# A change to a kernel

A Trainium2 kernel in raw Bass. Each change is traced through the code before it is run; then its result is given, and at the end why.

## The inputs

From the reference program:

~~~python
kernel_name = 'mk_cond_seq_d2_seqx_r2_3e1bd3'
~~~

The reference program's inputs, by name, type and shape:

~~~text
x: float32 [16, 512, 512]
itok_B_34_63: int32 [16]
fside_Bx16xSxS_0: float32 [16, 16, 512, 512]
condB_theta: float32 [16]
condB_phi: float32 [16]
mask_Bx1xSxS_bk0: bool [16, 1, 512, 512]
L0_cond_W_ada: float32 [512, 1024]
L0_cond_b_ada: float32 [1024]
L0_cond_Wq: float32 [512, 512]
L0_cond_bq: float32 [512]
L0_cond_Wk: float32 [512, 512]
L0_cond_bk: float32 [512]
L0_cond_Wv: float32 [512, 512]
L0_cond_bv: float32 [512]
L0_cond_Wo: float32 [512, 512]
L0_cond_bo: float32 [512]
L0_cond_W1: float32 [512, 2048]
L0_cond_b1: float32 [2048]
L0_cond_W2: float32 [2048, 512]
L0_cond_b2: float32 [512]
L0_cond_g2: float32 [512]
L0_cond_beta2: float32 [512]
~~~

## The kernel

This version passes the check below. Parts that the changes do not touch are left out, as marked.

~~~python
import math
from contextlib import ExitStack
import numpy as np
import concourse.bass as bass
from concourse import mybir
from concourse.alu_op_type import AluOpType as ALU
F32 = mybir.dt.float32
F32R = mybir.dt.float32r
BF16 = mybir.dt.bfloat16
I32 = mybir.dt.int32
U8 = mybir.dt.uint8
ACT = mybir.ActivationFunctionType
P = 128
EPS = 1e-5
SIGMOID_RATE = 1.702
# ... lines 16 to 22 left out
class Tally:
    def __init__(self, sem, per, unit=1):
        self.sem, self.per, self.unit = sem, per, unit
    def at(self, batch, index):
        return (batch + 1) * (self.per * self.unit) + (index + 1) * self.unit
    def wait(self, eng, batch, index):
        eng.wait_ge(self.sem, self.at(batch, index))
    def credit(self, eng, events):
        eng.sem_inc(self.sem, events * self.unit)
def layer_program(nc, x, steps, bias, theta, phi, mask, W_ada, b_ada, Wq, bq, Wk, bk, Wv, bv, Wo, bo,
                  W1, b1, W2, b2, g2, beta2, freqs, out):
    B, S, D = x.shape
    H = bias.shape[1]
    F = W1.shape[1]
    NT, NC = S // P, D // P
# ... lines 38 to 41 left out
    with ExitStack() as whole:
        def keep(name, shape, dt=F32):
            return whole.enter_context(nc.sbuf_tensor(name, shape, dt))
        ident = keep("ident", [P, P])
        mod = keep("mod", [P, 2, NC, B])
        rot = keep("rot", [P, 6, B])
        half_pow = keep("half_pow", [P, NT])
        with ExitStack() as stage:
            attention_stage(nc, stage, x, steps, bias, theta, phi, mask, W_ada, b_ada, (Wq, Wk, Wv), (bq, bk, bv),
                            freqs, ident, mod, rot, half_pow, ctx_dram, normal_dram)
        with ExitStack() as stage:
# ... lines 53 to 59 stand in the diff
    NE = 2 * NC
    HALF = NC // 2
    QSCALE = 1.0 / math.sqrt(32)
    PI_BELOW = 3.1415925
    with ExitStack() as local:
        def sb(name, shape, dt=F32):
            return local.enter_context(nc.sbuf_tensor(name, shape, dt))
        def sem(name):
            return local.enter_context(nc.semaphore(name))
# ... lines 69 to 76 left out
        ti = sb("ti", [P, B], I32)
# ... lines 78 to 81 left out
        ps = local.enter_context(nc.psum_tensor("ps_setup", [P, 512], F32))
# ... lines 83 to 85 left out
        with nc.Block() as block:
            @block.sync
            def _(sp):
                sp.dma_start(ti[:, :], steps.unsqueeze(0).broadcast_to([P, B])).then_inc(small_in, 16)
                sp.dma_start(fr[:, :], freqs.rearrange("(c p) -> p c", p=P), allow_slow_non_contiguous=True)\
                    .then_inc(small_in, 16)
                for n, angle in enumerate((theta, phi)):
                    for half in range(2):
                        sp.dma_start(ang[:, half * NA + HALF + n, :], angle.unsqueeze(0).broadcast_to([P, B]))\
                            .then_inc(small_in, 16)
                sp.dma_start(wada[:, :, :], W_ada.rearrange("(c p) d -> p c d", p=P)).then_inc(wada_in, 16)
                sp.dma_start(bada[:, :], b_ada.rearrange("(c p) -> p c", p=P), allow_slow_non_contiguous=True)\
                    .then_inc(late_in, 16)
                for n in range(2):
# ... lines 100 to 106 stand in the diff
            def _(pool):
                pool.memset(ident[:, :], 0.0).then_inc(pooled, 1)
                pool.memset(half_pow[:, :], -0.5).then_inc(pooled, 1)
                pool.wait_ge(pooled, 2)
                pool.affine_select(out=ident[:, :], in_=ident[:, :], compare_op=ALU.not_equal, fill=1.0, base=0,
                                   pattern=[[-1, P]], channel_multiplier=1).then_inc(pooled, 1)
            @block.vector
            def _(dve):
                dve.wait_ge(small_in, 16 * 6)
                dve.tensor_copy(tf[:, :], ti[:, :]).then_inc(made, 1)
                dve.wait_ge(made, 1)
                dve.tensor_scalar(tq[:, :], tf[:, :], 1.0 / NUM_STEPS, None, ALU.mult).then_inc(made, 1)
                dve.wait_ge(made, 2)
                dve.scalar_tensor_tensor(tr[:, :], tq[:, :], -64.0, tf[:, :], ALU.mult, ALU.add).then_inc(made, 1)
                dve.wait_ge(made, 3)
                dve.scalar_tensor_tensor(tr[:, :], tq[:, :], -32.0, tr[:, :], ALU.mult, ALU.add).then_inc(made, 1)
                dve.wait_ge(made, 4)
                dve.scalar_tensor_tensor(tr[:, :], tq[:, :], -4.0, tr[:, :], ALU.mult, ALU.add).then_inc(made, 1)
# ... lines 125 to 128 left out
                dve.tensor_scalar(tq[:, :], tq[:, :], RESCALE, None, ALU.mult).then_inc(made, 1)
# ... lines 130 to 140 left out
                dve.tensor_scalar(turns[:, :, :], turns[:, :, :], ROUND, None, ALU.add).then_inc(made, 1)
                dve.wait_ge(made, 14)
                dve.tensor_scalar(turns[:, :, :], turns[:, :, :], -ROUND, None, ALU.add).then_inc(made, 1)
# ... lines 144 to 148 left out
                dve.tensor_scalar(ang[:, NA:, :], ang[:, NA:, :], math.pi / 2, None, ALU.add).then_inc(made, 1)
# ... lines 150 to 158 left out
                dve.tensor_scalar(silu2[:, :, :], silu2[:, :, :], 0.5, None, ALU.mult).then_inc(made, 1)
# ... lines 160 to 165 left out
                dve.tensor_tensor(mod[:, :, :, :].rearrange("p a c b -> p (a c) b"),
                                  ps[:, 0:NE * B].rearrange("p (c b) -> p c b", b=B),
                                  bada[:, :].unsqueeze(2).broadcast_to([P, NE, B]), ALU.add).then_inc(made, 1)
                dve.tensor_scalar(rot[:, 4:6, :], rot[:, 0:2, :], -1.0, None, ALU.mult)
                dve.wait_ge(made, 25)
                dve.tensor_scalar(mod[:, 0, :, :], mod[:, 0, :, :], 1.0, None, ALU.add).then_inc(made, 1)
                dve.tensor_scalar(bqk[:, 0, :], bqk_in[:, 0, :], QSCALE, None, ALU.mult).then_inc(made, 1)
                dve.tensor_copy(bqk[:, 1, :], bqk_in[:, 1, :]).then_inc(made, 1)
            @block.scalar
            def _(act):
# ... lines 176 to 178 left out
                act.activation(trig_tanh[:, :, :], trig[:, :, :], ACT.Tanh, scale=0.5).then_inc(act_made, 1)
# ... lines 180 to 182 left out
                for n in range(3):
                    act.wait_ge(w_in[n], 16)
                    for c in range(NC):
                        act.activation(WH[n][:, c, :], wst[:, n, c, :], ACT.Copy).then_inc(scaled, 1)
            @block.tensor
            def _(pe):
# ... lines 189 to 196 left out
def attention_stage(nc, stage, x, steps, bias, theta, phi, mask, W_ada, b_ada, W_qkv, b_qkv, freqs, ident, mod, rot,
                    half_pow, ctx_dram, normal_dram):
    B, S, D = x.shape
    H = bias.shape[1]
    HD = D // H
    NT = S // P
    NC = D // P
    GH = P // HD
    NG = H // GH
    def sb(name, shape, dt=F32):
        return stage.enter_context(nc.sbuf_tensor(name, shape, dt))
    def sem(name):
        return stage.enter_context(nc.semaphore(name))
    WH = [sb(f"w{n}_hi", [P, NC, D], F32R) for n in "qkv"]
    WL = [sb(f"w{n}_lo", [P, NC, D], F32R) for n in "qkv"]
    bqk = sb("bqk", [P, 2, NG])
    xn = sb("xn", [P, NT, D])
    mask_raw = sb("mask_raw", [P, NT, S // 4], I32)
    x_in = Tally(sem("x_in"), 1, 16)
    mask_in = Tally(sem("mask_in"), 1, 16)
    def load_x(sp, b):
        sp.dma_start(xn[:, :, :], x[bass.ds(b, 1), :, :].rearrange("o (t p) d -> p (o t) d", p=P)).then_inc(x_in.sem, 16)
    def load_mask(sp, b):
# ... lines 220 to 250 stand in the diff
    NS = 3
    ps_score = bank("ps_score", NS)
    ps_probT = bank("ps_probT", 2)
    ps_ctx = bank("ps_ctx")
    ps_fill = bank("ps_fill", 2)
    dve_waited, pool_waited = sem("dve_waited"), sem("pool_waited")
    LEAD = 6
    TL = H * NT
    scored = Tally(sem("scored"), TL)
    maxed = Tally(sem("maxed"), TL)
    exped = Tally(sem("exped"), TL)
    turned = Tally(sem("turned"), TL)
    outT_act = Tally(sem("outT_act"), TL // 2)
    outT_dve = Tally(sem("outT_dve"), TL // 2)
    pv_done = Tally(sem("pv_done"), NG * NT)
# ... lines 266 to 280 stand in the diff
    vproj_done = Tally(sem("vproj_done"), NT)
    v_done = Tally(sem("v_done"), NT)
    rsum_done = Tally(sem("rsum_done"), NG)
    wide_done = Tally(sem("wide_done"), NG)
# ... lines 285 to 291 stand in the diff
                 for i in range(2)]
# ... lines 293 to 306 stand in the diff
              (52, 4, [("k", 5)]),
              (56, 4, [("q", 5)]),
              (60, 4, [("v", 5)])]
    order = []
    units = {}
    for first, n, fs in spread:
# ... lines 313 to 316 left out
        for k, unit in enumerate(todo):
            units.setdefault(first + k * n // len(todo), []).append(unit)
    stack_at = {}
    for g in range(2, NG + 2):
        for kind, first in (("k", STACK_K), ("q", STACK_Q)):
            for n in range(3 * GH):
                stack_at.setdefault(first[g - 2] + n // 2, []).append(((kind, g), n // 3, n % 3))
# ... lines 324 to 331 stand in the diff
    through = []
    for n in range(TL):
        through.append(("p", n))
        if n % (GH * NT) == NT:
            through.append(("r", n // (GH * NT)))
    place = {what: k for k, what in enumerate(through)}
    assert len(through) % 2 == 0
    def mode_of(b):
        return START if b < 0 else FIRST if b == 0 else MIDDLE if b < B - 1 else LAST
    def runs(mode, f):
        if mode in (FIRST, MIDDLE):
            return True
        ahead = f[0] == "x" or f[1] >= NG
        return ahead if mode == START else (not ahead if mode == LAST else False)
    def slots(mode):
        heads = range(3) if mode == END else range(H)
# ... lines 348 to 353 stand in the diff
            return (b, n // NT, n % NT) if mode in WHOLE else None
        return (b + 1, (n - TL) // NT, n % NT) if mode in AHEAD else None
    def probs(j, i):
        return prob_first[:, buffer_of[j], i, :] if i < NT // 2 else prob_last[:, j % 2, i - NT // 2, :]
    def probs_before(b, j, i):
        if i >= NT // 2:
            return (b, j - 2) if j >= 2 else (b - 1, j + H - 2)
# ... lines 361 to 366 stand in the diff
            if j % GH == 0:
                pv_done.wait(eng, b, NT * (j // GH) + i)
            copy(probT[:, j % GH, i, :], ps_probT[:, place["p", NT * j + i] % 2, :]).then_inc(done.sem, 1)
    def group_before(mode, b, g):
        if mode == START or (mode, g) == (FIRST, 0) or (mode == END and g > 0):
            return None
        return (b - 1, NG - 1) if g == 0 else (b, g - 1)
# ... lines 374 to 387 left out
    def wait_rows(eng, mode, b, f):
        kind, n = f
        if mode == START and n == NG:
            return
        prev, pb = (n - 1, b) if n > 2 else (NG + 1, b - 1)
        ahead, g, buf = group_of((kind, prev))
        for rows in (k_rows_in if kind == "k" else q_rows_in)[buf]:
            rows.wait(eng, *rows_event(pb + ahead, g))
    with nc.Block() as block:
        @block.sync
        def _(sp):
# ... lines 399 to 405 stand in the diff
                if (what, r) == (0, 0):
                    lo_done.wait(sp, b, qk_order.index(f))
                    if not started:
                        old = (b + ahead, g - 2) if g >= 2 else (b + ahead - 1, g + 2)
                        scored.wait(sp, old[0], GH * (old[1] + 1) * NT - 1)
                part = ((hi, hi, lo), (hi, lo, hi))[q][r][q]
                sp.dma_start(stacked[q][buf][HD * r:HD * (r + 1), what, :].bitcast(F32),
                             part[HD * what:HD * (what + 1), :].bitcast(F32))\
                    .then_inc((q_rows_in, k_rows_in)[q][buf][what].sem, 16)
            def body(mode, b):
                if mode == START:
                    for buf in range(2):
# ... lines 418 to 434 stand in the diff
                        if mode != END and runs(mode, f):
                            stack_rows(b, mode == START, f, h, r)
# ... lines 437 to 451 stand in the diff
                    if (j % GH, i) == (2, 0) and before is not None:
                        ctx_done.wait(sp, b, g)
                        cb, cg = before
                        sp.dma_start(ctx_dram[bass.ds(cb, 1), cg * P:(cg + 1) * P, :].rearrange("o p s -> p (o s)"),
                                     rsumT[:, :]).then_inc(ctx_out.sem, 16)
                if mode == END:
                    ctx_out.wait(sp, B, 0)
                    normal_out.wait(sp, B - 2, 0)
# ... lines 460 to 482 stand in the diff
                        split_x(-1, c)
                if mode in WHOLE:
                    mask_in.wait(pool, b - 1, 0)
                    masked.wait(pool, b - 1, TL // 2 - 1)
                    pool.sem_inc(pool_waited, 1)
                    pool.tensor_scalar(maskb[:, :, :], mask_raw[:, :, :].bitcast(U8), MASKED, 1.0, ALU.mult, ALU.mult)\
                        .then_inc(mask_ready.sem, 1)
# ... lines 490 to 506 stand in the diff
        def _(pe):
            def wait_turn_bank(mode, b, k):
                k -= 2
                while True:
                    if k < 0:
                        mode, b, k = mode_of(b - 1), b - 1, k + len(through)
                    kind, n = through[k]
                    if mode == START or kind == "p" and mode in WHOLE or kind == "r" and group_before(mode, b, n) is not None:
# ... lines 515 to 518 left out
                else:
                    rt_out.wait(pe, b, n)
            def wait_bank(mode, b, f):
                k = order.index(f) - 2
                if k < 0 and mode == START or k >= 0 and not runs(mode, order[k]):
                    return
# ... lines 525 to 530 stand in the diff
                else:
                    lo_done.wait(pe, ub, qk_order.index((kind, n)))
            def fill(mode, b, f, unit):
                kind, n = f
                ps = ps_fill[:, order.index(f) % 2, :]
                if unit == 0:
                    wait_bank(mode, b, f)
                if kind == "x":
                    if n == 0:
                        normed.wait(pe, b, NT - 1)
                    for t in range(NT):
                        mm = pe.transpose(ps[:, t * P:(t + 1) * P], xn[:, t, n * P:(n + 1) * P], ident[:, :])
                    mm.then_inc(xt_done.sem, 1)
                    return
                c, part = unit // 3, unit % 3
                if kind == "v":
                    cols = slice(n % NT * P, (n % NT + 1) * P)
                    left, right = (XH, XL, XH)[part][:, c, cols], (WH, WH, WL)[part][2][:, c, :]
                else:
# ... lines 550 to 558 stand in the diff
                    mm.then_inc(vproj_done.sem if kind == "v" else proj_done.sem, 1)
            def body(mode, b):
                if mode == START:
                    scored.credit(pe, TL)
                    turned.credit(pe, TL)
                    pv_done.credit(pe, NG * NT + NT)
                    proj_done.credit(pe, NG)
                    vproj_done.credit(pe, 2)
                    rt_done.credit(pe, NG + 1)
                for j, i in slots(mode):
                    g, h = j // GH, j % GH
                    before = group_before(mode, b, g)
                    if before is not None and h == 0:
                        pb, pg = before
                        ((outT_act if i % 2 == 0 else outT_dve)
                         .wait(pe, pb, 2 * (GH * pg + GH - 1) + i // 2))
                        if pg == 0:
                            v_done.wait(pe, *v_event(pb, i))
                        if i == 0:
                            ctx_done.wait(pe, b - 1 if g == 0 else b, NG - 1 if g == 0 else g - 1)
# ... lines 579 to 583 left out
                        mm.then_inc(pv_done.sem, 1)
                    t = score_tile(mode, b, j, i)
                    if t is not None:
# ... lines 587 to 589 left out
                        if n >= NS:
                            maxed.wait(pe, sb_, n - NS)
                        else:
                            maxed.wait(pe, sb_ - 1, TL - NS + n)
                        if si == 0:
                            q_rows_in[sg % 2][sj % GH].wait(pe, *rows_event(sb_, sg))
                            k_rows_in[sg % 2][sj % GH].wait(pe, *rows_event(sb_, sg))
                        pe.matmul(ps_score[:, (TL * sb_ + n) % NS, :], stacked[0][sg % 2][:, sj % GH, si * P:(si + 1) * P],
                                  stacked[1][sg % 2][:, sj % GH, :], start=True, stop=True).then_inc(scored.sem, 1)
# ... lines 599 to 610 left out
                    if h == 1 and i == 0 and before is not None:
                        wide_done.wait(pe, b, g)
# ... lines 613 to 617 left out
                        mm.then_inc(rt_done.sem, 1)
            batches(pe, body)
        @block.scalar
        def _(act):
            def body(mode, b):
                if mode == START:
                    exped.credit(act, TL)
# ... lines 625 to 637 stand in the diff
                        maxed.wait(act, tb, NT * tj + ti)
                        e = act.activation(probs(tj, ti), probs(tj, ti), ACT.Exp,
# ... lines 640 to 711 stand in the diff
                        copy_out(dve, 1, outT_dve, dve.tensor_copy, mode, b, j - 1, NT - 1)
                    elif mode != FIRST:
                        copy_out(dve, 1, outT_dve, dve.tensor_copy, MIDDLE if mode == END else mode, b - 1, H - 1, NT - 1)
                    t = score_tile(mode, b, j, i)
                    if t is not None:
                        tb, tj, ti = t
                        n = NT * tj + ti
                        scored.wait(dve, tb, n)
                        masked.wait(dve, tb, n // 2)
                        if ti % 2 == 0:
# ... lines 722 to 758 stand in the diff
                            dve.tensor_tensor(rsumT[:, :], ps_ctx[:, 0, :], rsumT[:, :], ALU.mult)\
                                .then_inc(ctx_done.sem, 1)
            batches(dve, body)
def load_ffn_block(nc, W1, b1, W2, b2, g2, beta2, Wo, bo, bv, W1H, W1L, W2H, W2L, wo, b1_all, b1_half, b2_rows,
                   ctx_dram, normal_dram, mod_dram, ident, mod, ctx, yr, mod_rows):
    D, F = W1.shape
    NC, NF = D // P, F // P
    with ExitStack() as local:
        def sb(name, shape, dt=F32):
            return local.enter_context(nc.sbuf_tensor(name, shape, dt))
        def sem(name):
            return local.enter_context(nc.semaphore(name))
# ... lines 771 to 778 left out
        ps = local.enter_context(nc.psum_tensor("ps_load", [P, NC, 512], F32))
# ... lines 780 to 790 left out
        with nc.Block() as block:
            @block.sync
            def _(sp):
                sp.dma_start(bo_rows[0:NB, :], bo.unsqueeze(0).broadcast_to([NB, D])).then_inc(bo_in, 16)
# ... lines 795 to 797 left out
                for c in range(NC):
                    if c == 1:
                        sp.dma_start(wo[:, :, :], Wo.rearrange("(c p) d -> p c d", p=P)).then_inc(rest_in, 16)
                    if c == 2:
                        sp.dma_start(b2_rows[:, :], b2.unsqueeze(0).broadcast_to([P, D])).then_inc(rest_in, 16)
# ... lines 803 to 821 left out
            def _(act):
                act.wait_ge(cols_in, 64)
                for c in range(NC):
                    act.wait_ge(w1_in[c], 16)
                    act.activation(W1H[:, c, :], w1[:, c, :], ACT.Copy, scale=g2_col[:, c:c + 1]).then_inc(w1_hi, 1)
                for f in range(NF):
# ... lines 828 to 830 left out
                    act.activation(W2H[:, f, :], w2[q % 2][:, f % Q, :], ACT.Copy).then_inc(w2_hi, 1)
            @block.vector
            def _(dve):
# ... lines 834 to 836 left out
                dve.tensor_tensor(bo_rows[0:NB, :], ps_first[0:NB, 1, :], bo_rows[0:NB, :], ALU.add).then_inc(bias_added, 1)
                dve.wait_ge(cols_in, 64)
                dve.tensor_copy(bv_wide, bv_col[:, :].unsqueeze(2).broadcast_to([P, NC, NB])).then_inc(bv_widened, 1)
# ... lines 840 to 868 left out
            def _(pool):
                for q in range(4):
                    if q == 1:
                        pool.wait_ge(first_in, 32)
                        for t in range(NC):
                            pool.tensor_tensor(yr[:, t, :], yr[:, t, :], mod_rows[:, 0, :], ALU.mult).then_inc(first_scaled, 1)
                            pool.wait_ge(first_scaled, t + 1)
                            pool.tensor_tensor(yr[:, t, :], yr[:, t, :], mod_rows[:, 1, :], ALU.add).then_inc(first_shifted, 1)
# ... lines 877 to 881 left out
            def _(pe):
# ... lines 883 to 910 left out
def ffn_stage(nc, stage, W1, b1, W2, b2, g2, beta2, Wo, bo, bv, ident, mod, rot, half_pow, ctx_dram, normal_dram, mod_dram, out):
    B, S, D = out.shape
    F = W1.shape[1]
    NT, NC, NF = S // P, D // P, F // P
    assert B % 2 == 0
    def sb(name, shape, dt=F32):
        return stage.enter_context(nc.sbuf_tensor(name, shape, dt))
    def sem(name):
        return stage.enter_context(nc.semaphore(name))
    W1H, W1L = (sb(f"w1_{n}", [P, NC, F], F32R) for n in ("hi", "lo"))
    W2H, W2L = (sb(f"w2_{n}", [P, NF, D], F32R) for n in ("hi", "lo"))
# ... lines 922 to 929 left out
    HH, HL = (sb(f"h_{n}", [P, NC, S], F32R) for n in ("hi", "lo"))
# ... lines 931 to 933 left out
    GHI, GLO = (sb(f"g_{n}", [P, 2, S], F32R) for n in ("hi", "lo"))
    turned_out = sb("turned_out", [P, 2, D // 4, 4])
    rot_now = sb("rot_now", [P, 6])
    stats = sb("stats2", [P, 6])
    mean_var = sb("mean_var2", [P, 2, 2])
    var_eps = sb("var_eps2", [P, 2])
    rstd = sb("rstd2", [P, 2])
# ... lines 941 to 943 left out
    dve_waited, pool_waited = sem("dve_waited2"), sem("pool_waited2")
# ... lines 945 to 954 left out
    pow_done = Tally(sem("pow_done2"), NT)
# ... lines 956 to 971 left out
    START, FIRST, MIDDLE, LAST, END = "start", "first", "middle", "last", "end"
    WHOLE = (FIRST, MIDDLE, LAST)
    AHEAD = (START, FIRST, MIDDLE)
# ... lines 975 to 987 left out
    with nc.Block() as block:
        @block.sync
        def _(sp):
            def body(mode, b, par):
# ... lines 992 to 998 left out
                if mode in (FIRST, MIDDLE):
                    shifted.wait(sp, b - 1, NT - 1)
                    sp.dma_start(mod_rows[:, :, :].rearrange("p a d -> p (a d)"),
                                 mod_dram[bass.ds(b + 1, 1), :].broadcast_to([P, 2 * D])).then_inc(rows_in.sem, 16)
# ... lines 1003 to 1014 left out
                if mode == END:
                    for s in range(2):
                        out_done[s].wait(sp, B, NT // 2 - 1)
            batches(sp, body)
        @block.tensor
        def _(pe):
# ... lines 1021 to 1077 left out
        def _(act):
            def body(mode, b, par):
# ... lines 1080 to 1082 left out
                for f in range(NF + LAG):
                    if mode in WHOLE and f < NF:
# ... lines 1085 to 1087 left out
                        act.activation(gate[:, :], ps_h[:, f % 2, :], ACT.Tanh, bias=b1_half[:, f:f + 1],
                                       scale=SIGMOID_RATE / 2).then_inc(tanh_done.sem, 1)
                    if mode in AHEAD and f in h_at:
                        for c in h_at[f]:
                            zT_done.wait(act, b, c)
                            act.activation(HH[:, c, :], ps_y[:, c % 2, :], ACT.Copy).then_inc(hh_done.sem, 1)
                    if mode in WHOLE and f < NF:
                        ffn2.wait(act, b if f >= 2 else b - 1, NT * ((f - 2) if f >= 2 else NF - 2 + f) + NT - 1)
                        g_done.wait(act, b, f)
                        act.activation(GHI[:, f % 2, :], g[:, :], ACT.Copy).then_inc(ghi_done.sem, 1)
            batches(act, body)
        @block.gpsimd
        def _(pool):
            def body(mode, b, par):
# ... lines 1102 to 1106 left out
                for f in range(NF + LAG):
                    if mode in (MIDDLE, LAST, END) and f < NT:
# ... lines 1109 to 1114 left out
                        pool.sem_inc(pool_waited, 1)
# ... lines 1116 to 1123 left out
                    if mode in (FIRST, MIDDLE) and f in scale_at:
# ... lines 1125 to 1128 left out
                        pool.tensor_tensor(yr[:, t, :], yr[:, t, :], mod_rows[:, 0, :], ALU.mult).then_inc(scaled.sem, 1)
# ... lines 1130 to 1139 left out
        def _(dve):
# ... lines 1141 to 1206 left out
def arrays_of(inputs):
# ... lines 1208 to 1211 left out
    half = arrays['x'].shape[2] // 2
# ... lines 1213 to 1226 left out
~~~

## The check

Each version is built for the chip and then run in the instruction-level simulator with its race detector on. The run must end, and the outputs must be finite and agree with the reference within bounds. A version can fail by a data race, a semaphore race, a deadlock, NaN or inf, wrong values, a read of memory that it has not written, or a refusal by the build. The simulator fills memory that was never written with NaN and refuses most reads of bytes that still belong to an earlier tile.

## Change 1, to the kernel above

~~~diff
--- before.py
+++ after.py
@@ -53,7 +53,7 @@
             ffn_stage(nc, stage, W1, b1, W2, b2, g2, beta2, Wo, bo, bv, ident, mod, rot, half_pow, ctx_dram, normal_dram,
                       mod_dram, out)
 def setup_block(nc, steps, theta, phi, W_ada, b_ada, W_qkv, b_qkv, freqs, ident, mod, rot, half_pow, WH, WL, bqk,
-                load_x, load_mask):
+                load_x):
     B = steps.shape[0]
     D = W_ada.shape[0]
     NC = D // P
@@ -100,7 +100,6 @@
                     sp.dma_start(bqk_in[:, n, :], b_qkv[n].rearrange("(c p) -> p c", p=P),
                                  allow_slow_non_contiguous=True).then_inc(late_in, 16)
                 load_x(sp, 0)
-                load_mask(sp, 0)
                 for n in range(3):
                     sp.dma_start(wst[:, n, :, :], W_qkv[n].rearrange("(c p) d -> p c d", p=P)).then_inc(w_in[n], 16)
             @block.gpsimd
@@ -220,31 +219,30 @@
         sp.dma_start(mask_raw[:, :, :], mask[bass.ds(b, 1), 0, :, :].rearrange("o (t p) k -> p (o t) k", p=P))\
             .then_inc(mask_in.sem, 16)
     setup_block(nc, steps, theta, phi, W_ada, b_ada, W_qkv, b_qkv, freqs, ident, mod, rot, half_pow, WH, WL, bqk,
-                load_x, load_mask)
-    xf = sb("xf", [P, 2, S])
+                load_x)
+    xf = [sb("xf", [P, S]), mask_raw[:, :, :].rearrange("p t k -> p (t k)").bitcast(F32)]
     XH = sb("x_hi", [P, NC, S], F32R)
     XL = sb("x_lo", [P, NC, S], F32R)
     hi = [sb(f"{n}_hi", [P, S], F32R) for n in "qk"]
     lo = [sb(f"{n}_lo", [P, S], F32R) for n in "qk"]
     stacked = [[sb(f"{n}_rows{i}", [3 * HD, GH, S], F32R) for i in range(2)] for n in "qk"]
-    VR = 6
+    VR = 5
     V = sb("v", [P, VR, D])
     prob_first = sb("prob_first", [P, 3, NT // 2, S])
     prob_last = sb("prob_last", [P, 2, NT // 2, S])
     buffer_of = [j % 3 for j in range(H - 1)] + [1]
     probT = sb("probT", [P, GH, NT, S])
-    biasm = sb("biasm", [P, 2, NT, S])
+    BR = 5
+    biasm = sb("biasm", [P, BR, 2, S])
     maskb = sb("maskb", [P, NT, S], BF16)
     negmax = sb("negmax", [P, 2, NT])
     sums = sb("sums", [P, 2, NT, GH])
-    neg_mean = sb("neg_mean", [P, NT])
     rsum_wide = sb("rsum_wide", [P, NT, GH, HD])
     rsumT = sb("rsumT", [P, S])
     stats = sb("stats", [P, NT, 6])
     mean_var = sb("mean_var", [P, NT, 2])
     var_eps = sb("var_eps", [P, NT])
     rstd = sb("rstd", [P, NT])
-    mod_now = sb("mod_now", [P, 2, NC])
     def bank(name, n=1):
         t = stage.enter_context(nc.psum_tensor(name, [P, n, 512], F32))
         return t
@@ -266,15 +264,14 @@
     masked = Tally(sem("masked"), TL // 2)
     mask_ready = Tally(sem("mask_ready"), 1)
     pow_done = Tally(sem("pow_done"), 1)
-    stats_done = Tally(sem("stats_done"), 1)
-    negated = Tally(sem("negated"), 1)
-    dve_step = sem("dve_step")
+    eps_added = Tally(sem("eps_added"), 1)
+    stats_made = Tally(sem("stats_made"), NT)
+    stats_done = Tally(sem("stats_done"), NT)
     normed = Tally(sem("normed"), NT)
     xt_done = Tally(sem("xt_done"), NC)
     xf_done = Tally(sem("xf_done"), NC)
     xh_done = Tally(sem("xh_done"), NC)
     xl_done = Tally(sem("xl_done"), NC)
-    mod_done = Tally(sem("mod_done"), 1)
     proj_done = Tally(sem("proj_done"), 2 * NG)
     hi_done = Tally(sem("hi_done"), 2 * NG)
     lo_done = Tally(sem("lo_done"), 2 * NG)
@@ -285,7 +282,7 @@
     rt_done = Tally(sem("rt_done"), NG)
     rt_out = Tally(sem("rt_out"), NG)
     ctx_done = Tally(sem("ctx_done"), NG)
-    bias_in = [Tally(sem(f"bias_in{s}"), TL // 8, 16) for s in range(4)]
+    bias_in = [sem(f"bias_in{s}") for s in range(BR)]
     q_rows_in = [[Tally(sem(f"q_rows_in{i}_{h}"), NG // 2, 16 * 3) for h in range(GH)]
                  for i in range(2)]
     k_rows_in = [[Tally(sem(f"k_rows_in{i}_{h}"), NG // 2, 16 * 3) for h in range(GH)]
@@ -293,14 +290,14 @@
     ctx_out = Tally(sem("ctx_out"), NG, 16)
     normal_out = Tally(sem("normal_out"), 1, 16)
     UNITS = 3 * NC
-    STACK_K, STACK_Q = (10, 26, 42, 58), (12, 30, 44, 62)
-    spread = [(0, 4, [("k", 2)]),
-              (4, 4, [("q", 2)]),
-              (8, 4, [("v", 2)]),
-              (12, 4, [("v", 3)]),
-              (20, 4, [("k", 3)]),
-              (24, 4, [("q", 3)]),
-              (28, 1, [("x", 0)]), (30, 1, [("x", 1)]), (31, 1, [("x", 2)]), (32, 1, [("x", 3)]),
+    STACK_K, STACK_Q = (10, 28, 42, 58), (12, 32, 46, 62)
+    spread = [(4, 3, [("k", 2)]),
+              (7, 3, [("q", 2)]),
+              (10, 3, [("v", 2)]),
+              (13, 3, [("v", 3)]),
+              (20, 5, [("k", 3)]),
+              (25, 5, [("q", 3)]),
+              (31, 1, [("x", 0)]), (33, 1, [("x", 1)]), (34, 1, [("x", 2)]), (35, 1, [("x", 3)]),
               (36, 4, [("k", 4)]),
               (40, 4, [("q", 4)]),
               (44, 4, [("v", 4)]),
@@ -324,8 +321,12 @@
     complete = {f: slot for slot in sorted(units) for f, _ in units[slot]}
     qk_order = [f for f in order if f[0] in "qk"]
     assert len(order) % 2 == 0 and len(qk_order) == 2 * NG
-    NORM_AT, SPLIT_AT = (14, 15, 16, 17), {20: (0,), 21: (1, 2), 22: (3,)}
-    STATS_AT, AGGR_AT, PICK_AT = (9, 10, 11, 12), 13, 27
+    HI_AT = {("k", 2): 7, ("q", 2): 9, ("k", 3): 25, ("q", 3): 30, ("k", 4): 39, ("q", 4): 43, ("k", 5): 55, ("q", 5): 59}
+    OUT_AT = {("k", 2): 9, ("q", 2): 11, ("v", 2): 13, ("v", 3): 16, ("k", 3): 27, ("q", 3): 31,
+              ("k", 4): 41, ("q", 4): 45, ("v", 4): 48, ("k", 5): 57, ("q", 5): 61, ("v", 5): 65}
+    NORM_AT, SPLIT_AT = (8, 9, 10, 11), {21: (0,), 22: (1, 2), 23: (3,)}
+    STORE_AT, LOAD_AT, MASK_AT = 24, 36, 44
+    STATS_AT, AGGR_AT = (43, 47, 51, 59), 62
     START, FIRST, MIDDLE, LAST, END = "start", "first", "middle", "last", "end"
     WHOLE = (FIRST, MIDDLE, LAST)
     AHEAD = (START, FIRST, MIDDLE)
@@ -348,6 +349,9 @@
         return [(j, i) for j in heads for i in range(NT)]
     def completed_at(mode, j, i):
         return [f for f in order if complete[f] == NT * j + i and runs(mode, f)]
+    def out_at(mode, b, slot):
+        found = [(b - 1, f) for f in order if OUT_AT.get(f) == TL + slot and b >= 0 and runs(mode_of(b - 1), f)]
+        return found + [(b, f) for f in order if OUT_AT.get(f) == slot and mode != END and runs(mode, f)]
     def score_tile(mode, b, j, i):
         n = NT * j + i + LEAD
         if n < TL:
@@ -361,6 +365,9 @@
         same = [k for k in range(H) if buffer_of[k] == buffer_of[j]]
         k = same.index(j)
         return (b, same[k - 1]) if k > 0 else (b - 1, same[-1])
+    def bias_place(b, u):
+        k = TL // 2 * b + u
+        return k % BR, k // BR + 1
     def copy_out(eng, parity, done, copy, mode, b, j, i):
         if mode in WHOLE and i % 2 == parity:
             turned.wait(eng, b, NT * j + i)
@@ -399,7 +406,8 @@
             def load_bias(b, u):
                 h, half = u // 2, u % 2
                 src = bias[bass.ds(b, 1), h, 2 * half * P:2 * (half + 1) * P, :].rearrange("o (t p) k -> p (o t) k", p=P)
-                sp.dma_start(biasm[:, h % 2, 2 * half:2 * half + 2, :], src).then_inc(bias_in[u % 4].sem, 16)
+                s, _ = bias_place(b, u)
+                sp.dma_start(biasm[:, s, :, :], src).then_inc(bias_in[s], 16)
             def stack_rows(b, started, f, what, r):
                 q = "qk".index(f[0])
                 ahead, g, buf = group_of(f)
@@ -418,17 +426,16 @@
                         for h in range(GH):
                             k_rows_in[buf][h].credit(sp, NG // 4)
                             q_rows_in[buf][h].credit(sp, NG // 4)
-                    for s in range(4):
-                        bias_in[s].credit(sp, TL // 8)
                     ctx_out.credit(sp, NG + 1)
-                    for u in range(4):
+                    for u in range(BR):
                         load_bias(0, u)
                 for j, i in slots(mode):
+                    slot = NT * j + i
                     t = score_tile(mode, b, j, i)
                     if t is not None and t[2] % 2 == 1:
-                        u = 2 * t[1] + t[2] // 2 + 4
+                        u = 2 * t[1] + t[2] // 2 + BR
                         nb, nu = (t[0], u) if u < 2 * H else (t[0] + 1, u - 2 * H)
-                        if not (mode == LAST and u >= 2 * H):
+                        if nb < B:
                             maxed.wait(sp, t[0], NT * t[1] + t[2])
                             load_bias(nb, nu)
                     for f, h, r in stack_at.get(NT * j + i, []):
@@ -437,15 +444,17 @@
                     for f, h, r in stack_at.get(H * NT + NT * j + i, []):
                         if mode in WHOLE:
                             stack_rows(b - 1, mode == FIRST, f, h, r)
-                    if ("x", 0) in completed_at(mode, j, i):
+                    if slot == STORE_AT and mode in AHEAD:
                         normed.wait(sp, b, NT - 1)
                         sp.dma_start(normal_dram[bass.ds(b + 1, 1), :, :].rearrange("o (t p) d -> p (o t) d", p=P),
                                      xn[:, :, :]).then_inc(normal_out.sem, 16)
-                    if (j, i) == (1, 0) and mode in (FIRST, MIDDLE):
-                        xt_done.wait(sp, b - 1, NC - 1)
-                        normal_out.wait(sp, b - 1, 0)
-                        load_x(sp, b + 1)
+                    if slot == LOAD_AT and b + 2 < B:
+                        xt_done.wait(sp, b, NC - 1)
+                        normal_out.wait(sp, b, 0)
+                        load_x(sp, b + 2)
+                    if slot == MASK_AT and mode in AHEAD:
                         mask_ready.wait(sp, b, 0)
+                        xl_done.wait(sp, b, NC - 1)
                         load_mask(sp, b + 1)
                     g = j // GH
                     before = group_before(mode, b, g)
@@ -460,23 +469,27 @@
             batches(sp, body)
         @block.gpsimd
         def _(pool):
+            def spread_of(b):
+                stats_done.wait(pool, b, NT - 1)
+                pool.tensor_scalar(var_eps[:, :], mean_var[:, :, 1], EPS, None, ALU.add).then_inc(eps_added.sem, 1)
+                eps_added.wait(pool, b, 0)
+                pool.tensor_tensor(rstd[:, :], var_eps[:, :], half_pow[:, :], ALU.pow).then_inc(pow_done.sem, 1)
             def norm(b, t):
                 if t == 0:
                     pow_done.wait(pool, b, 0)
-                    negated.wait(pool, b, 0)
-                    pool.sem_inc(pool_waited, 1)
-                pool.tensor_scalar(xn[:, t, :], xn[:, t, :], neg_mean[:, t:t + 1], rstd[:, t:t + 1], ALU.add, ALU.mult)\
+                pool.tensor_scalar(xn[:, t, :], xn[:, t, :], mean_var[:, t, 0:1], rstd[:, t:t + 1], ALU.subtract, ALU.mult)\
                     .then_inc(normed.sem, 1)
             def split_x(b, c):
                 xf_done.wait(pool, b, c)
-                pool.tensor_tensor(XL[:, c, :], xf[:, c % 2, :], XH[:, c, :].bitcast(F32), ALU.subtract)\
+                xh_done.wait(pool, b, c)
+                pool.sem_inc(pool_waited, 1)
+                pool.tensor_tensor(XL[:, c, :], xf[c % 2][:, :], XH[:, c, :].bitcast(F32), ALU.subtract)\
                     .then_inc(xl_done.sem, 1)
             def body(mode, b):
                 if mode == START:
                     masked.credit(pool, TL // 2)
                     mask_ready.credit(pool, 1)
-                    stats_done.wait(pool, -1, 0)
-                    pool.tensor_tensor(rstd[:, :], var_eps[:, :], half_pow[:, :], ALU.pow).then_inc(pow_done.sem, 1)
+                    spread_of(-1)
                     for t in range(NT):
                         norm(-1, t)
                     for c in range(NC):
@@ -490,17 +503,16 @@
                     mask_ready.wait(pool, b, 0)
                     for u in range(TL // 2):
                         if u == NORM_AT[0] - 1 and mode != LAST:
-                            stats_done.wait(pool, b, 0)
-                            pool.tensor_tensor(rstd[:, :], var_eps[:, :], half_pow[:, :], ALU.pow).then_inc(pow_done.sem, 1)
+                            spread_of(b)
                         if u in NORM_AT and mode != LAST:
                             norm(b, NORM_AT.index(u))
                         for c in SPLIT_AT.get(u, ()):
                             if mode != LAST:
                                 split_x(b, c)
                         j, half = u // 2, u % 2
-                        s = u % 4
-                        bias_in[s].wait(pool, b, u // 4)
-                        tile = biasm[:, j % 2, 2 * half:2 * half + 2, :]
+                        s, loads = bias_place(b, u)
+                        pool.wait_ge(bias_in[s], 16 * loads)
+                        tile = biasm[:, s, :, :]
                         pool.tensor_tensor(tile, tile, maskb[:, 2 * half:2 * half + 2, :], ALU.add).then_inc(masked.sem, 1)
             batches(pool, body)
         @block.tensor
@@ -525,6 +537,7 @@
                 kind, n = order[k]
                 ub = b if k >= 0 else b - 1
                 if kind == "x":
+                    xh_done.wait(pe, ub, n)
                     xf_done.wait(pe, ub, n)
                 elif kind == "v":
                     v_done.wait(pe, ub, n - 2)
@@ -550,9 +563,8 @@
                     q = "qk".index(kind)
                     _, g, _ = group_of(f)
                     cols = slice(g * P, (g + 1) * P)
-                    if f == ("k", NG) and unit == 0:
-                        xl_done.wait(pe, b, NC - 1)
-                        xh_done.wait(pe, b, NC - 1)
+                    if f == ("k", NG) and part == 0:
+                        xl_done.wait(pe, b, c)
                     left, right = (WH, WL, WH)[part][q][:, c, cols], (XH, XH, XL)[part][:, c, :]
                 mm = pe.matmul(ps, left, right, start=(unit == 0), stop=(unit == UNITS - 1))
                 if unit == UNITS - 1:
@@ -625,13 +637,22 @@
                     outT_act.credit(act, TL // 2)
                     hi_done.credit(act, NG)
                     rt_out.credit(act, NG + 1)
+                    wide_done.credit(act, NG + 1)
                 for j, i in slots(mode):
                     g, h = j // GH, j % GH
+                    slot = NT * j + i
                     copy_out(act, 0, outT_act, lambda o, ps: act.activation(o, ps, ACT.Copy), mode, b, j, i)
                     if h == 1 and i == 1 and group_before(mode, b, g) is not None:
                         rt_done.wait(act, b, g)
                         ctx_out.wait(act, b if g else b - 1, g - 1 if g else NG - 1)
                         act.activation(rsumT[:, :], ps_probT[:, place["r", g] % 2, :], ACT.Copy).then_inc(rt_out.sem, 1)
+                    before = group_before(mode, b, g)
+                    if (h, i) == (0, 2) and before is not None:
+                        rsum_done.wait(act, b, g)
+                        rt_done.wait(act, b - 1 if g == 0 else b, NG - 1 if g == 0 else g - 1)
+                        act.activation(rsum_wide[:, :, :, :],
+                                       sums[:, before[1] % 2, :, :].unsqueeze(3).broadcast_to([P, NT, GH, HD]), ACT.Copy)\
+                            .then_inc(wide_done.sem, 1)
                     t = score_tile(mode, b, j, i)
                     if t is not None:
                         tb, tj, ti = t
@@ -640,72 +661,51 @@
                                            bias=negmax[:, tj % 2, ti:ti + 1], scale=-1.0,
                                            accum_out=sums[:, (tj // GH) % 2, ti, tj % GH:tj % GH + 1])
                         e.then_inc(exped.sem, 1)
-                    for f in completed_at(mode, j, i):
-                        kind, n = f
-                        ps = ps_fill[:, order.index(f) % 2, :]
-                        if kind == "x":
+                    if mode != END:
+                        for kind, n in [f for f in completed_at(mode, j, i) if f[0] == "x"]:
                             xt_done.wait(act, b, n)
-                            if n == 0:
-                                mod_done.wait(act, b, 0)
-                            if n >= 2:
-                                xl_done.wait(act, b, n - 2)
-                                xh_done.wait(act, b, n - 2)
-                            elif mode != START:
-                                xl_done.wait(act, b - 1, n + 2)
-                                xh_done.wait(act, b - 1, n + 2)
                             if n == 0 and mode != START:
                                 proj_done.wait(act, b, NG - 1)
                                 vproj_done.wait(act, b, 1)
-                            for o, done in ((XH[:, n, :], xh_done), (xf[:, n % 2, :], xf_done)):
-                                act.activation(o, ps, ACT.Identity, bias=mod_now[:, 1, n:n + 1],
-                                               scale=mod_now[:, 0, n:n + 1]).then_inc(done.sem, 1)
-                        elif kind in "qk":
+                            act.activation(XH[:, n, :], ps_fill[:, order.index((kind, n)) % 2, :], ACT.Identity,
+                                           bias=mod[:, 1, n, b + 1:b + 2], scale=mod[:, 0, n, b + 1:b + 2])\
+                                .then_inc(xh_done.sem, 1)
+                        for f in [f for f in order if HI_AT.get(f) == slot and runs(mode, f)]:
+                            kind, n = f
                             q = "qk".index(kind)
-                            m = qk_order.index(f)
                             _, gg, buf = group_of(f)
-                            proj_done.wait(act, b, m)
+                            proj_done.wait(act, b, qk_order.index(f))
                             wait_rows(act, mode, b, f)
-                            act.activation(hi[q][:, :], ps, ACT.Identity, bias=bqk[:, q, gg:gg + 1])\
-                                .then_inc(hi_done.sem, 1)
+                            act.activation(hi[q][:, :], ps_fill[:, order.index(f) % 2, :], ACT.Identity,
+                                           bias=bqk[:, q, gg:gg + 1]).then_inc(hi_done.sem, 1)
             batches(act, body)
         @block.vector
         def _(dve):
-            def norm(mode, b, slot):
-                if slot in STATS_AT:
-                    t = STATS_AT.index(slot)
-                    if t == 0:
-                        x_in.wait(dve, b, 0)
-                    dve.bn_stats(stats[:, t, :], xn[:, t, :]).then_inc(dve_step, 1)
-                if slot == AGGR_AT:
-                    dve.wait_ge(dve_step, steps_at(b, NT))
-                    dve.sem_inc(dve_waited, 1)
-                    for t in range(NT):
-                        dve.bn_aggr(mean_var[:, t, :], stats[:, t, :]).then_inc(dve_step, 1)
-                    dve.wait_ge(dve_step, steps_at(b, 2 * NT))
-                    if mode != START:
-                        normed.wait(dve, b - 1, NT - 1)
-                    dve.tensor_scalar(neg_mean[:, :], mean_var[:, :, 0], -1.0, None, ALU.mult).then_inc(negated.sem, 1)
-                    dve.tensor_scalar(var_eps[:, :], mean_var[:, :, 1], EPS, None, ALU.add).then_inc(stats_done.sem, 1)
-                if slot == PICK_AT:
-                    if mode != START:
-                        xf_done.wait(dve, b - 1, NC - 1)
-                    dve.tensor_copy(mod_now[:, :, :], mod[:, :, :, bass.ds(b + 1, 1)].rearrange("p a c o -> p a (c o)"))\
-                        .then_inc(mod_done.sem, 1)
-            def steps_at(b, n):
-                return (b + 1) * (2 * NT) + n
+            def moments(b, t):
+                if t == 0:
+                    x_in.wait(dve, b, 0)
+                dve.bn_stats(stats[:, t, :], xn[:, t, :]).then_inc(stats_made.sem, 1)
+            def aggregate(b):
+                stats_made.wait(dve, b, NT - 1)
+                if b >= 0:
+                    normed.wait(dve, b - 1, NT - 1)
+                dve.sem_inc(dve_waited, 1)
+                for t in range(NT):
+                    dve.bn_aggr(mean_var[:, t, :], stats[:, t, :]).then_inc(stats_done.sem, 1)
             def body(mode, b):
                 if mode == START:
                     maxed.credit(dve, TL)
                     outT_dve.credit(dve, TL // 2)
                     lo_done.credit(dve, NG)
                     v_done.credit(dve, 2)
-                    wide_done.credit(dve, NG + 1)
                     rsum_done.credit(dve, NG + 1)
                     ctx_done.credit(dve, NG + 1)
+                    for t in range(NT):
+                        moments(-1, t)
+                    aggregate(-1)
                 for j, i in slots(mode):
                     g, h = j // GH, j % GH
-                    if mode in AHEAD:
-                        norm(mode, b, NT * j + i)
+                    slot = NT * j + i
                     if i > 0:
                         copy_out(dve, 1, outT_dve, dve.tensor_copy, mode, b, j, i - 1)
                     elif j > 0:
@@ -722,37 +722,45 @@
                             ob, oj = probs_before(tb, tj, ti)
                             turned.wait(dve, ob, NT * oj + NT - 1)
                         dve.sem_inc(dve_waited, 1)
-                        dve.tensor_tensor_reduce(probs(tj, ti), ps_score[:, (TL * tb + n) % NS, :], biasm[:, tj % 2, ti, :],
+                        dve.tensor_tensor_reduce(probs(tj, ti), ps_score[:, (TL * tb + n) % NS, :],
+                                                 biasm[:, bias_place(tb, n // 2)[0], n % 2, :],
                                                  -1.0, LOWEST, ALU.add, ALU.min,
                                                  negmax[:, tj % 2, ti:ti + 1]).then_inc(maxed.sem, 1)
-                    for f in ([f for f in completed_at(mode, j, i) if f[0] == "v"]
-                              + [f for f in completed_at(mode, j, i - 1) if f[0] != "v"]):
+                    for kind, n in [f for f in completed_at(mode, j, i) if f[0] == "x" and mode != END]:
+                        xt_done.wait(dve, b, n)
+                        if n >= 2:
+                            xl_done.wait(dve, b, n - 2)
+                        elif mode != START:
+                            xl_done.wait(dve, b - 1, n + 2)
+                        if n == 1 and mode != START:
+                            mask_ready.wait(dve, b, 0)
+                        dve.tensor_scalar(xf[n % 2][:, :], ps_fill[:, order.index((kind, n)) % 2, :],
+                                          mod[:, 0, n, b + 1:b + 2], mod[:, 1, n, b + 1:b + 2], ALU.mult, ALU.add)\
+                            .then_inc(xf_done.sem, 1)
+                    for pb, f in out_at(mode, b, slot):
                         kind, n = f
                         ps = ps_fill[:, order.index(f) % 2, :]
-                        if kind == "x":
-                            continue
                         if kind == "v":
-                            vproj_done.wait(dve, b, n - 2)
-                            pv_done.wait(dve, b, (n - 2) % NT)
-                            dve.tensor_copy(V[:, (NT * b + n) % VR, :], ps).then_inc(v_done.sem, 1)
+                            vproj_done.wait(dve, pb, n - 2)
+                            pv_done.wait(dve, pb if n < VR else pb + 1, (n - VR) % NT)
+                            dve.tensor_copy(V[:, (NT * pb + n) % VR, :], ps).then_inc(v_done.sem, 1)
                         else:
                             q = "qk".index(kind)
                             _, gg, _ = group_of(f)
-                            hi_done.wait(dve, b, qk_order.index(f))
+                            hi_done.wait(dve, pb, qk_order.index(f))
                             dve.scalar_tensor_tensor(lo[q][:, :], ps, bqk[:, q, gg:gg + 1], hi[q][:, :].bitcast(F32),
                                                      ALU.add, ALU.subtract).then_inc(lo_done.sem, 1)
+                    if b + 2 < B:
+                        if slot in STATS_AT:
+                            moments(b + 1, STATS_AT.index(slot))
+                        if slot == AGGR_AT:
+                            aggregate(b + 1)
                     before = group_before(mode, b, g)
                     if before is not None:
                         if h == 0 and i == 1:
                             pb, pg = before
                             exped.wait(dve, pb, NT * GH * (pg + 1) - 1)
                             dve.reciprocal(sums[:, pg % 2, :, :], sums[:, pg % 2, :, :]).then_inc(rsum_done.sem, 1)
-                        if h == 0 and i == 2:
-                            rsum_done.wait(dve, b, g)
-                            rt_done.wait(dve, b - 1 if g == 0 else b, NG - 1 if g == 0 else g - 1)
-                            dve.tensor_copy(rsum_wide[:, :, :, :],
-                                            sums[:, pg % 2, :, :].unsqueeze(3).broadcast_to([P, NT, GH, HD]))\
-                                .then_inc(wide_done.sem, 1)
                         if h == 1 and i == 3:
                             pv_done.wait(dve, b, NT * g + NT - 1)
                             rt_out.wait(dve, b, g)
~~~

### Trace

1. Hunks in order.
- Setup: `load_mask` is dropped.
- `xf` becomes one [P,S] buffer plus a view of `mask_raw`.
- `VR` goes from 6 to 5, `biasm` becomes five half-head slots, and `neg_mean` and `mod_now` go.
- Semaphores: `eps_added`, `stats_made`, `stats_done`, raw `bias_in`. Removed: `negated`, `dve_step`, `mod_done`.
- Tables: `STACK_*`, `spread`, `HI_AT`, `OUT_AT`, `NORM_AT`, `STORE_AT`, `LOAD_AT`, `MASK_AT`, `STATS_AT`. New helpers: `out_at`, `bias_place`.
- SP: bias, x, mask and store timing.
- Pool: eps, pow, `norm` by subtraction, `split_x` waits.
- PE: bank waits and per-c `xl_done`.
- ACT: `rsum_wide`, `XH` and `hi`.
- DVE: statistics, `xf`, `V` and `lo`.

2. Sizes. `HD`=32 follows from QSCALE. The printed tables fit NT=4, NC=4, GH=4, H=16, NG=4, TL=64, S=D=512. Per partition, `xf` and `V` lose 2 KiB each and `biasm` gains 4 KiB (16 to 20). Two small tiles leave, so space does not grow. `mask_raw` is 4*128 words, which viewed as F32 is [P,512], the size of `xf[0]`.

3. Who loads mask 0 now? START (b=-1) reaches slot 44. `mask_ready.wait(sp,-1,0)` needs 1, the pool credit, and `xl_done.wait(sp,-1,3)` needs 4, given by pool's START splits. `mask_in` then becomes 16, and FIRST waits `mask_in.wait(pool,-1,0)`=16. At b=0, slot 44 raises it to 32, which batch 1 waits for.

4. Can `xf[1]` overwrite a mask in use? x1 at slot 33 waits `mask_ready.wait(dve,b,0)`, which follows the pool's read and its `mask_in` wait. It also waits `xl_done(b-1,3)`. x3 waits `xl_done(b,1)`. The mask DMA waits `xl_done(b,3)`, the last read of the alias. Every access to those bytes is ordered.

5. Bias ring. k=32b+u, slot k%5, wait 16*(k//5+1). START loads u=0..4, each to 16. After tile 1, u=5 goes to slot 0, behind `maxed.wait` on tile 1, the last reader of u=0; pool waits for 32. Middle: tile 63 gives u=36, so batch b+1, u=4, k=32(b+1)+4, five above k=32b+31. Last: `nb < B` stops it. No two loads of one slot are in flight together.

6. V ring with five slots. v2 replaces the previous batch's tile 1 and waits index (2-5)%4=1. v3 waits 2 and v4 waits 3. v5 replaces this batch's tile 0 and waits `pv_done(pb+1,0)`. For pb=-1 that is 17, within the START credit of 20. Its write falls at DVE slot 1 of the next batch, and PE's slot 0 gives the event. q2's bank wait at slot 7 comes later. The lines with the PV operand are left out; nothing printed gives it another modulus.

7. Is a fill bank rewritten before it is read? `order` has 16 entries, x0 at index 6.
- k2 completes at 6, hi 7, lo 9; v2 takes the bank at 10.
- q2: 9, 9, 11; v3 at 13. v2 out 13; k3 at 20. v3 out 16; q3 at 25.
- k3: 24, 25, 27; x0 at 31. q3: 29, 30, 31; x1 at 33.
- k4: 39, 39, 41; v4 at 44. q4 out 45; k5 at 52. v4 out 48; q5 at 56. k5 out 57; v5 at 60. q5 out 61; next k2. v5 out 65; next q2 at slot 7.

`wait_bank` checks each by count, x banks with both `xh_done` and `xf_done`. `out_at` carries v5 over with `mode_of(b-1)`, and LAST emits none.

8. Stacked rows. k3's old readers are group 1, tile 31, issued at PE slot 25; SP starts at 28. k4 waits tile 47 (slot 41) and starts at 42. k5 waits tile 63 (slot 57) and starts at 58. First uses are slots 26, 42, 58 and 74, after Q rows end at 17, 37, 51 and 67. `wait_rows` guards `hi`. Since row DMAs wait `lo_done`, `lo` is guarded behind `hi_done`.

9. Do the x splits form a cycle? Pool u=21 splits c=0, written by DVE at slot 31, where its tile 37 needs only u=18. u=22 splits 1 and 2, from slots 33 and 34; x2 waits split 0. x3 at slot 35 waits split 1, ahead of mask-add 22. PE at slot 39 waits split 3 at u=23, which depends on slot 35. Bias u=21 is issued at SP slot 27 and u=22 at 29. No wait points forward.

10. x and statistics. Setup loads x[0] (16). START slot 36 loads x[1] after `xt_done` and the store. `moments(0,0)` at slot 43 needs 32. `aggregate(0)` at slot 62 needs `stats_made` 8 and `normed` 4, protecting `mean_var`. Pool needs it at u=7, used at DVE slot 8 of the next batch. The DVE slot 62 work needs only early masks. The last aggregate is B-2, which normalizes x[B-1]. Stores number B, matching END's `normal_out.wait(sp, B - 2, 0)`.

11. Norm arithmetic. `mean_var[:, t, 0:1]` subtracted, then times `rstd`, equals the former form. Pool's pow waits `eps_added`, as add and pow touch the same bytes. In `split_x`, XH is ACT-written and `xh_done` is waited.

12. `XH` WAR: x0 waits `proj_done(b,3)` and `vproj_done(b,1)`, the last old PE uses. Old pool reads precede them through `xl_done`. New PE reads of c wait `xl_done(b,c)`, behind both writers. Direct `mod[..., b+1:b+2]` has b+1 at most B-1. b must be a Python integer here, as `mode_of(b)` and the `% NS` index already use it so.

13. `rsum_wide` on ACT: `rsum_done` follows the DVE reciprocal at i=1, and `rt_done` frees the old buffer. The credit NG+1 moves with the producer. Later exps writing `sums` are eight slots on, behind ACT's `rt_done` wait at h=1, which follows PE's `wide_done` wait. PE waits `wide_done` at h=1.

14. New pair: ACT reads `ps_fill` for XH while DVE reads the same bank for xf, both after `xt_done` with nothing between them. The Trainium skill's PSUM page says ScalarE-read with VectorE-read on one bank and quadrant collides on the chip. Nothing closes this on hardware. As a memory race, though, it is read against read and the bytes do not change. Whether the simulator's detector counts it is not shown; the risk stays open.

15. Weighing. Counts, rings, aliasing and slot orders close. The riskiest new memory access is `xf[1]` over `mask_raw`, closed by `mask_ready.wait(dve, b, 0)` and `xl_done.wait(sp, b, NC - 1)`. The main remaining doubt is the shared PSUM read of step 14, reported as a bank conflict if the detector covers reads. The forecast is a pass, with A-versus-B uncertainty from that pair.

Verdict before the run: it passes the check (chance of passing: 66 in 100).

### Result

The version failed with a data race.

~~~text
PsumBankConflict: PSUM bank conflict (core 0): Activation READ(ps_fill) and the earlier DVE READ(ps_fill) both use PSUM bank 6, partitions 0-31, and nothing orders them: the earlier instruction is DVE instruction #50 and engine Activation is only synchronized with DVE instructions through #49.
Prior Instruction I-22030 : DVE TensorScalarPtr wait:S[xt_done]>=1 out=[dt.float32@xf_set:[[512, 128], [1, 512]]] in=[dt.float32@ps_fill_set:[[1024, 128], [1, 512]], dt.float32@mod_set:[[128, 128], [1, 1]], dt.float32@mod_set+64:[[128, 128], [1, 1]]] op0=AluOpType.mult reverse0=False op1=AluOpType.add reverse1=False apply_transpose=False is_tensor_scalar_addr=False is_scalar_tensor_tensor=False is_tensor_tensor_scan=False negate_second_output=False  update:S[xf_done]++1
Current Instruction I-17509 : ACT Activation wait:S[xt_done]>=1 out=[dt.float32r@x_hi_set:[[2048, 128], [1, 512]]] in=[dt.float32@ps_fill_set:[[1024, 128], [1, 512]], dt.float32@mod_set+64:[[128, 128], [1, 1]], dt.float32@mod_set:[[128, 128], [1, 1]], 0] func=ActivationFunctionType.Identity  update:S[xh_done]++1
~~~

## Trying a fix

Step 14 already found this: the message's Activation READ and DVE READ of `ps_fill`, bank 6, are the `XH` and `xf` reads, both waiting only on `xt_done`>=1. The repair must order them; `xh_done` on DVE does so without holding ACT behind the `xl_done` waits.

~~~diff
--- before.py
+++ after.py
@@ -728,5 +728,5 @@
                                                  negmax[:, tj % 2, ti:ti + 1]).then_inc(maxed.sem, 1)
                     for kind, n in [f for f in completed_at(mode, j, i) if f[0] == "x" and mode != END]:
-                        xt_done.wait(dve, b, n)
+                        xh_done.wait(dve, b, n)
                         if n >= 2:
                             xl_done.wait(dve, b, n - 2)
~~~

DVE now reads each x bank after ACT's read, and ACT's own `xt_done` wait still orders both behind PE. The counts match: one `xh_done` per x chunk. The new wait closes no visible cycle, since ACT at slots 31 to 35 needs only DVE work placed before the x read. No space changes. A later fault that the early stop hid, perhaps in left-out lines, is the main risk. Chance of passing: 77 in 100.

The patched version passed the check.

The pass confirms that `xh_done.wait(dve, b, n)` orders the two reads. It cures the fault at all four x units and keeps the split of work; only the forbidden overlap goes. The `hi`/`lo` pair on the same banks already had this order from `hi_done`. One full run tested it, and the patched version was not run on a chip.

## Why change 1 failed

The deciding rule is on the Trainium skill's PSUM page: two engines may not access one bank and quadrant together, reads included. In the passing kernel one ACT loop, `for o, done in ((XH[:, n, :], xh_done), (xf[:, n % 2, :], xf_done))`, did both reads in turn.

Results on a chip could be wrong: the page gives ScalarE-read with VectorE-read as raising `PSUM_COLLISION` and mostly returning wrong data when they overlap.

The trace in hindsight. Step 14 found the exact pair and then discounted it: "it is read against read and the bytes do not change", and "Whether the simulator's detector counts it is not shown". The first statement is true of the bytes but does not clear the pair, since the rule covers reads against reads. The second left open what the run then showed: the check counts two unordered reads of one PSUM bank and quadrant by two engines and reports them as a data race. Step 15 weighed the pair as a doubt and forecast a pass.

The printed code sufficed to show that the pair is unordered: neither consumer waits for the other's `xh_done` or `xf_done` before its read. It is met in START, at the first x unit, so it also comes early. Step 7 checked that a fill bank is not rewritten before it is read, not that its two readers are ordered.

The bias slots, the V ring, the stacked row slots and the mask alias of steps 4, 5, 6 and 8 hold, and the patched version keeps them all.

To carry over. When a change splits the consumers of one PSUM bank between ScalarE and VectorE, check that a wait orders the two reads themselves, directly or through other waits. A shared wait on the producing matmul does not order them, and unordered accesses by two engines to one bank and quadrant count as a conflict, reads included.
